# A change to a kernel

A Trainium2 kernel in raw Bass. Each change is traced through the code before it is run; then its result is given, and at the end why.

## The inputs

The reference program's inputs, by name, type and shape:

~~~text
L0_attn_x: float32 [4, 2048, 512]
L0_attn_ln_g: float32 [512]
L0_attn_ln_b: float32 [512]
L0_attn_W_qkv: float32 [512, 1536]
L0_attn_b_qkv: float32 [1536]
L0_attn_W_gate: float32 [512, 512]
L0_attn_b_gate: float32 [512]
L0_attn_W_proj: float32 [512, 512]
L0_attn_b_proj: float32 [512]
L0_ffn_U1: float32 [512, 128]
L0_ffn_V1: float32 [128, 2048]
L0_ffn_b1: float32 [2048]
L0_ffn_U2: float32 [2048, 128]
L0_ffn_V2: float32 [128, 512]
L0_ffn_b2: float32 [512]
~~~

## The kernel

This version passes the check below. Parts that the changes do not touch are left out, as marked.

~~~python
import concourse.bass as bass
from concourse import mybir
from contextlib import ExitStack
F32 = mybir.dt.float32
F32R = mybir.dt.float32r
ALU = mybir.AluOpType
ACT = mybir.ActivationFunctionType
AX = mybir.AxisListType
P = 128
BATCHES = 4
SEQ = 2048
DM = 512
HEAD = 32
DFF = 2048
RANK = 128
KT = DM // P
HPG = P // HEAD
FT = DFF // P
PAIRS = FT // 2
CHUNKS = BATCHES * SEQ // P
POSITIONS = SEQ // P
GROUP = 2 * P
# ... lines 23 to 25 left out
class Chunk:
    def __init__(self, p, off):
        self.p, self.off = p, off
        self.slot = off % 4
        self.half = off % 2
        m = 4 * p + off if isinstance(p, int) else None
        self.exists = m is None or 0 <= m < CHUNKS
        self.first = m is not None and m < BATCHES
        self.row = (p + off // 4) * P
    def done(self, per=1, i=1):
        return self.p * (4 * per) + (per * self.off + i)
    def dmas(self):
        return self.p * 16 + 16 * (self.off // 4 + 1)
class Group:
    def __init__(self, p, off):
        self.p, self.off = p, off
        g = 2 * p + off if isinstance(p, int) else None
        self.exists = g is None or 0 <= g < GROUPS
    def done(self, per=1, i=1):
        return self.p * (2 * per) + (per * self.off + i)
    def chunk(self, a):
        return Chunk(self.p, 2 * self.off + a)
# ... lines 48 to 51 left out
def is_last(p):
    return isinstance(p, int) and p == POSITIONS
# ... lines 54 to 63 left out
def block_kernel(nc, x, ln_g, ln_b, w_qkv, b_qkv, w_gate, b_gate, w_proj, b_proj,
                 u1, v1, b1, u2, v2, b2, out, carry_dram):
    ctx = ExitStack()
    with ctx:
        def sb(name, shape, dt=F32):
            return ctx.enter_context(nc.sbuf_tensor(name, shape, dt))
        def sb_over(name, over, shape, dt):
            with nc.sbuf_tensor(name, shape, F32) as first:
                pass
            return first, sb(over, shape, dt)
# ... lines 74 to 79 left out
        u2_hi, u2_lo = sb("u2_hi", [P, FT, RANK], F32R), sb("u2_lo", [P, FT, RANK], F32R)
        v2_hi, v2_lo = sb("v2_hi", [P, DM], F32R), sb("v2_lo", [P, DM], F32R)
        GATE, KEY, QUERY, VALUE = range(4)
        bias = sb("bias", [P, 4, DM])
        bias_proj = sb("bias_proj", [P, DM])
        bias_out = sb("bias_out", [P, DM])
        cols = sb("cols", [P, FT + 2 * KT])
        b1_cols, g_cols, lnb_cols = cols[:, 0:FT], cols[:, FT:FT + KT], cols[:, FT + KT:FT + 2 * KT]
        causal_r = sb("causal", [P, P], F32R)
        causal = causal_r[:, :].bitcast(F32)
        ident = sb("ident", [P, P])
        minus_half, eps_col = sb("minus_half", [P, 1]), sb("eps_col", [P, 1])
        xs = sb("xs", [P, 4, DM])
        x1s = sb("x1s", [P, 4, DM])
        zs = sb("zs", [P, DM])
        gate = sb("gate", [P, DM])
# ... lines 96 to 104 stand in the diff
        small = sb("small", [P, 4, 6])
        stats1, moments1 = sb("stats1", [P, 6]), sb("moments1", [P, 2])
        small1 = sb("small1", [P, 2])
# ... lines 108 to 119 stand in the diff
        h_hi = sb("h_hi", [P, 2, 2 * GROUP], F32R)
        h_full, h_lo = sb_over("h_full", "h_lo", [P, 2, 2 * GROUP], F32R)
        lnb_wide = probs[:, 0, :].rearrange("p (k n) -> p k n", k=KT)
        def bank(name):
            return ctx.enter_context(nc.psum_tensor(name, [P, DM], F32))
        ps_a = bank("ps_a")
        ps_b = bank("ps_b")
        ps_t = bank("ps_t")
        ps_c = bank("ps_c")
# ... lines 129 to 143 stand in the diff
        s = {n: sem(n) for n in names}
        x_in = [sem(f"x_in{i}") for i in range(4)]
        stored = [sem(f"stored{i}") for i in range(4)]
        carry_out = [sem(f"carry_out{i}") for i in range(4)]
        stage_in = [sem(f"stage_in{i}") for i in range(6)]
        wq_v = w_qkv.rearrange("(k p) n -> k p n", p=P)
        wg_v = w_gate.rearrange("(k p) n -> k p n", p=P)
        tiles = [(wg_v[k, :, :], wx_hi[:, k, GATE, :], wx_lo[:, k, GATE, :], None, None) for k in range(KT)]
        for group, third in ((KEY, 1), (QUERY, 0), (VALUE, 2)):
            tiles += [(wq_v[k, :, third * DM:(third + 1) * DM], wx_hi[:, k, group, :],
# ... lines 154 to 156 left out
        flat = "p k n -> p (k n)"
        tiles.append((u1.rearrange("(k p) n -> p k n", p=P), u1_hi[:, :, :].rearrange(flat),
                      u1_lo[:, :, :].rearrange(flat), None, None))
# ... lines 160 to 179 left out
        def _(sp):
            def load_x(c):
                if not c.exists:
                    return
                wait(sp, s["x1_steps"], Chunk(c.p, c.off - 4).done(3, 1))
                sp.dma_start(xs[:, c.slot, :], x[c.slot, bass.ds(c.row, P), :]).then_inc(x_in[c.slot], 16)
            def store(c):
                sp.wait_ge(s["result_ready"], c.done())
                sp.dma_start(out[c.slot, bass.ds(c.row, P), :], x1s[:, c.slot, :]).then_inc(stored[c.slot], 16)
# ... lines 189 to 193 left out
            def load_tiles(ts):
                for t in ts:
                    src, slot = tiles[t][0], stage(t)
                    if t >= 6:
                        sp.wait_ge(s["stage_lo"], t - 5)
                        used = sum(w <= t - 6 for w in with_bias)
                        if used:
                            sp.wait_ge(s["stage_bias"], used)
# ... lines 202 to 209 left out
            def step(p, b):
# ... lines 211 to 218 left out
                if c.exists:
                    sp.wait_ge(s["den_steps"], c.done(6, 2))
                    sp.dma_start(carry_dram[c.slot:c.slot + 1, :], key_sums[P - 1:P, :])\
                        .then_inc(carry_out[c.slot], 16)
                after = Chunk(p, b + 1)
                if after.exists and not after.first:
                    sp.wait_ge(carry_out[c.slot], c.dmas())
# ... lines 226 to 233 left out
        def _(pool):
            E = nc.gpsimd
            E.memset(causal, 1.0).then_inc(s["consts_pool"], 1)
            E.memset(ident[:, :], 0.0).then_inc(s["consts_pool"], 1)
            E.memset(minus_half[:, :], -0.5).then_inc(s["consts_pool"], 1)
            E.memset(eps_col[:, :], EPS).then_inc(s["consts_pool"], 1)
            E.memset(probs[:, 0, :], 1.0).then_inc(s["consts_pool"], 1)
            pool.wait_ge(s["consts_pool"], 5)
            E.affine_select(out=causal_r[:, :], in_=causal, compare_op=ALU.is_ge, fill=0.0, base=0,
                            pattern=[[1, P]], channel_multiplier=-1).then_inc(s["consts_pool"], 1)
            E.affine_select(out=ident[:, :], in_=ident[:, :], compare_op=ALU.not_equal, fill=1.0, base=0,
                            pattern=[[-1, P]], channel_multiplier=1).then_inc(s["consts_pool"], 1)
            pool.wait_ge(s["cols_ready"], 1)
            for k in range(KT):
                E.tensor_scalar(lnb_wide[:, k, :], lnb_wide[:, k, :], lnb_cols[:, k:k + 1], 0.0,
                                ALU.mult, ALU.add).then_inc(s["wide"], 1)
            def tiny(out_, a, b, op, sem_):
                E.tensor_tensor(out_, a, b, op).then_inc(sem_, 1)
            def small_stats(c):
# ... lines 253 to 256 left out
                wait(pool, s["value_ready"], Chunk(c.p, c.off - 4).done())
# ... lines 258 to 268 left out
            def add_bias(c):
                if c.exists:
                    pool.wait_ge(s["z_ready"], c.done())
                    E.tensor_tensor(xs[:, c.slot, :], xs[:, c.slot, :], bias_proj[:, :], ALU.add)\
                        .then_inc(s["xb_ready"], 1)
            pool.wait_ge(s["consts_pool"], 7)
# ... lines 275 to 278 left out
            def h_tail(g, i):
                pool.wait_ge(s["h_hi_ready"], g.done(PAIRS, i + 1))
                E.tensor_tensor(h_lo[:, i % 2, :], h_full[:, i % 2, :], h_hi[:, i % 2, :].bitcast(F32),
                                ALU.subtract).then_inc(s["h_lo_ready"], 1)
            def step(p, b):
                n, c, d = Chunk(p, b), Chunk(p, b - 1), Chunk(p, b - 2)
                ffn = Group(p, (b - 3) // 2) if b % 2 else Group(p, (b - 4) // 2)
                pairs = range(4) if b % 2 else range(4, 8)
                if d.exists:
# ... lines 288 to 313 stand in the diff
                    E.tensor_tensor(keys[:, n.half, :], keys[:, n.half, :], eps_wide, ALU.add)\
                        .then_inc(s["key_ready"], 1)
                    pool.wait_ge(s["query_steps"], n.done(3, 3))
                    E.tensor_tensor(queries[:, :], queries[:, :], eps_wide, ALU.add)\
                        .then_inc(s["query_ready"], 1)
                if ffn.exists and not is_last(p):
                    if b % 2:
                        h_tail(ffn, pairs[0])
                    h_tail(ffn, pairs[1])
                add_bias(Chunk(p, b + 1))
                if n.exists:
                    pool.wait_ge(s["key_hi_ready"], n.done())
                    E.tensor_tensor(key_lo[:, :], keys[:, n.half, :], key_hi[:, :].bitcast(F32),
                                    ALU.subtract).then_inc(s["key_lo_ready"], 1)
                if ffn.exists and not is_last(p):
                    h_tail(ffn, pairs[2])
                    h_tail(ffn, pairs[3])
                if c.exists:
                    pool.wait_ge(s["x1_steps"], c.done(3, 3))
                    wait(pool, s["z1_ready"], d.done())
                    tiny(small1[:, 0:1], moments1[:, 1:2], eps_col[:, :], ALU.add, s["x1_small"])
                    pool.wait_ge(s["x1_small"], c.done(2, 1))
# ... lines 336 to 339 left out
        def _(act):
# ... lines 341 to 343 left out
            act.wait_ge(s["vectors_turned"], 1)
            E.activation(cols[:, :], ps_q[:, 0:FT + 2 * KT], ACT.Copy).then_inc(s["cols_ready"], 1)
            act.wait_ge(s["cols_ready"], 1)
# ... lines 347 to 351 left out
            def tile_heads(ts):
                for t in ts:
# ... lines 354 to 356 left out
                    E.activation(hi, stage(t), ACT.Copy, scale=scale).then_inc(s["stage_hi"], 1)
# ... lines 358 to 361 left out
            for group, third in ((KEY, 1), (QUERY, 0), (VALUE, 2)):
                act.dma_start(bias[:, group, :], b_row[:, third * DM:(third + 1) * DM].broadcast_to([P, DM]))\
                    .then_inc(s["biases"], 16)
            tile_heads(range(6, FIRST))
            act.dma_start(bias_proj[:, :], b_proj.rearrange("(a n) -> a n", a=1).broadcast_to([P, DM]))\
                .then_inc(s["late_biases"], 16)
            act.dma_start(bias_out[:, :], b2.rearrange("(a n) -> a n", a=1).broadcast_to([P, DM]))\
                .then_inc(s["late_biases"], 16)
            def gelu(g, i):
                act.wait_ge(s["h_done"], g.done(PAIRS, i + 1))
                for a in range(2):
                    last = E.activation(h_full[:, i % 2, a * GROUP:(a + 1) * GROUP],
# ... lines 374 to 386 stand in the diff
                    E.activation(gate[:, :], gate[:, :], ACT.Sigmoid, accum_out=gate_sum[:, :])\
                        .then_inc(s["gate_sig"], 1)
                if isinstance(p, int) and 4 * p + b == 0:
                    tile_heads(early_tiles)
                if d.exists:
                    act.wait_ge(s["tx_done"], d.done())
                    E.activation(x1t_hi[:, :, d.half * P:(d.half + 1) * P],
# ... lines 394 to 428 stand in the diff
                        .then_inc(s["ot_hi_ready"], 1)
# ... lines 430 to 435 stand in the diff
                if isinstance(p, int) and 4 * p + b < 3:
                    tile_heads(late_tiles[b])
            steps(act, step)
        @block.vector
        def _(dve):
            E = nc.vector
            def x_stats_wait(c):
                if c.exists:
                    dve.wait_ge(x_in[c.slot], c.dmas())
                    wait(dve, s["x_small"], Chunk(c.p, c.off - 4).done(6, 6))
            def x_stats(c):
                if c.exists:
                    E.bn_stats(stats[:, c.slot, :], xs[:, c.slot, :]).then_inc(s["x_stats"], 1)
            def x_moments(c):
                if c.exists:
                    E.bn_aggr(moments[:, c.slot, :], stats[:, c.slot, :]).then_inc(s["x_stats"], 1)
            def x_norm(c):
                if c.exists:
                    dve.wait_ge(s["x_small"], c.done(6, 2))
                    before = Chunk(c.p, c.off - 3)
                    if before.exists:
# ... lines 457 to 465 stand in the diff
                x_stats(Chunk(0, m))
                dve.wait_ge(s["x_stats"], 2 * m + 1)
                x_moments(Chunk(0, m))
            first_stats(0)
            x_norm(Chunk(0, 0))
            dve.wait_ge(s["cols_ready"], 1)
            def z_tail(c):
                if c.exists:
                    dve.wait_ge(s["zt_hi_ready"], c.done())
                    E.tensor_tensor(zt_lo[:, :, :].rearrange(flat), ps_t[:, :],
                                    zt_hi[:, :, :].rearrange(flat).bitcast(F32), ALU.subtract)\
                        .then_inc(s["zt_ready"], 1)
            def tile_tails(ts):
                for t in ts:
                    _, hi, lo, k, _ = tiles[t]
                    dve.wait_ge(s["stage_hi"], t + 1)
                    if k is None:
                        E.tensor_tensor(lo, stage(t), hi.bitcast(F32), ALU.subtract)\
                            .then_inc(s["stage_lo"], 1)
                    else:
                        E.scalar_tensor_tensor(out=lo, in0=stage(t), scalar=g_cols[:, k:k + 1],
                                               in1=hi.bitcast(F32), op0=ALU.mult, op1=ALU.subtract)\
                            .then_inc(s["stage_lo"], 1)
# ... lines 489 to 494 left out
            for i, group in enumerate(bias_order):
                dve.wait_ge(s["stage_bias"], KT * (i + 1))
                ps = bias_banks[i]
                E.tensor_tensor(bias[:, group, :], ps[:, :], bias[:, group, :], ALU.add)\
                    .then_inc(s["bias_ready"], 1)
            dve.wait_ge(s["bias_ready"], 3)
            def squared_relu(n, done, chain, ps, group, dst, between=lambda: None):
                dve.wait_ge(done, n.done())
                E.scalar_tensor_tensor(out=dst, in0=ps[:, :], scalar=small[:, n.slot, 4:5],
                                       in1=bias[:, group, :], op0=ALU.mult, op1=ALU.add).then_inc(chain, 1)
                dve.wait_ge(chain, n.done(3, 1))
                E.scalar_tensor_tensor(out=dst, in0=dst, scalar=gate_scale[:, 1:2], in1=gate[:, :],
                                       op0=ALU.mult, op1=ALU.mult).then_inc(chain, 1)
                between()
# ... lines 509 to 522 stand in the diff
                pairs = range(4) if b % 2 else range(4, 8)
                finishing = is_last(p)
                def x1t_tail():
                    if d.exists:
                        dve.wait_ge(s["x1t_hi_ready"], d.done())
                        part = slice(d.half * P, (d.half + 1) * P)
                        E.tensor_tensor(x1t_lo[:, :, part], ps_t[:, :].rearrange("p (k n) -> p k n", k=KT),
                                        x1t_hi[:, :, part].bitcast(F32), ALU.subtract).then_inc(s["x1t_ready"], 1)
                if n.exists:
                    dve.wait_ge(s["gate_done"], n.done())
                    E.tensor_tensor(gate[:, :], ps_b[:, :], bias[:, GATE, :], ALU.add)\
                        .then_inc(s["gate_evac"], 1)
                    dve.wait_ge(s["gate_sig"], n.done())
                    E.tensor_scalar(gate_scale[:, 0:1], gate_sum[:, :], 1.0 / DM, EPS, ALU.mult, ALU.add)\
# ... lines 537 to 540 left out
                    dve.wait_ge(s["x_small"], n.done(6, 6))
                    squared_relu(n, s["key_done"], s["key_steps"], ps_a, KEY, keys[:, n.half, :],
# ... lines 543 to 545 left out
                if b % 2:
                    g = Group(p, (b - 5) // 2)
                    for a in range(2):
                        if g.exists:
                            r = g.chunk(a)
                            ps = (ps_c, ps_d)[a]
                            dve.wait_ge(s["result_done"], g.done(2, a + 1))
                            dve.wait_ge(s["x1b_ready"], r.done())
                            E.tensor_tensor(x1s[:, r.slot, :], ps[:, :], x1s[:, r.slot, :], ALU.add)\
                                .then_inc(s["result_ready"], 1)
                if n.exists:
                    if c.exists:
# ... lines 558 to 574 stand in the diff
                                           scalar=small[:, n.slot, 4:5], in1=bias[:, VALUE, :],
# ... lines 576 to 595 stand in the diff
                        mine = state_bd[q, c.slot, :, q]
                        new = ps_c[:, :].rearrange("p (k n) -> p k n", k=KT)[q, :, q]
                        last = E.tensor_tensor(mine, new, mine, ALU.add)
                    last.then_inc(s["state_ready"], 1)
                    dve.wait_ge(s["ot_hi_ready"], c.done())
# ... lines 601 to 611 stand in the diff
                    if c.exists:
                        dve.wait_ge(carry_out[c.slot], c.dmas())
                    if n.first:
                        E.tensor_copy(key_sums[:, :], ps_b[:, :]).then_inc(den_steps, 1)
                    else:
                        dve.wait_ge(s["carry_in"], Chunk(n.p, n.off - 4).done(16, 16))
                        E.tensor_tensor(key_sums[:, :], ps_b[:, :], key_sums[:, :], ALU.add).then_inc(den_steps, 1)
                    dve.wait_ge(den_steps, n.done(6, 1))
                    dve.wait_ge(s["query_ready"], n.done())
                    E.tensor_tensor(gate[:, :], key_sums[:, :], queries[:, :], ALU.mult).then_inc(den_steps, 1)
                    dve.wait_ge(den_steps, n.done(6, 2))
                    E.tensor_reduce(den[:, 0, :], gate[:, :].rearrange("p (h d) -> p h d", d=HEAD), AX.X,
                                    ALU.add).then_inc(den_steps, 1)
                    dve.wait_ge(den_steps, n.done(6, 3))
                    E.tensor_scalar(den[:, 1, :], den[:, 0, :], EPS, None, ALU.add).then_inc(den_steps, 1)
                    dve.wait_ge(den_steps, n.done(6, 4))
                    E.reciprocal(den[:, 2, :], den[:, 1, :]).then_inc(den_steps, 1)
                    dve.wait_ge(den_steps, n.done(6, 5))
                    by_head = queries[:, :].rearrange("p (h d) -> p h d", d=HEAD)
                    E.tensor_tensor(by_head, by_head, den[:, 2, :].unsqueeze(2).broadcast_to([P, NH, HEAD]),
                                    ALU.mult).then_inc(den_steps, 1)
                if c.exists:
                    dve.wait_ge(s["y_done"], c.done())
                    dve.wait_ge(s["xb_ready"], c.done())
                    before = Chunk(c.p, c.off - 4)
                    if before.exists:
                        dve.wait_ge(stored[c.slot], before.dmas())
                    E.tensor_tensor(x1s[:, c.slot, :], ps_a[:, :], xs[:, c.slot, :], ALU.add)\
                        .then_inc(s["x1_steps"], 1)
                    dve.wait_ge(s["x1_steps"], c.done(3, 1))
                    E.bn_stats(stats1[:, :], x1s[:, c.slot, :]).then_inc(s["x1_steps"], 1)
                    dve.wait_ge(s["x1_steps"], c.done(3, 2))
                    wait(dve, s["x1_small"], d.done(2, 2))
# ... lines 645 to 647 left out
                if c.exists:
                    E.bn_aggr(moments1[:, :], stats1[:, :]).then_inc(s["x1_steps"], 1)
                if ahead.exists:
                    dve.wait_ge(s["x_stats"], ahead.done(2, 1))
                if c.exists:
                    dve.wait_ge(s["x1_small"], c.done(2, 2))
# ... lines 654 to 658 left out
                    E.tensor_scalar(zs[:, :], x1s[:, c.slot, :], moments1[:, 0:1], small1[:, 1:2],
                                    ALU.subtract, ALU.mult).then_inc(s["z1_ready"], 1)
# ... lines 661 to 669 left out
        def _(pe):
            E = nc.tensor
            def product(ps, weights, moving, start=True, stop=True):
                last = len(weights) - 1
                for i, ((wh, wl), (mh, ml)) in enumerate(zip(weights, moving)):
                    E.matmul(ps, wh, mh, start=start and i == 0, stop=False)
                    E.matmul(ps, wh, ml, start=False, stop=False)
                    mm = E.matmul(ps, wl, mh, start=False, stop=stop and i == last)
                return mm
            def transpose4(src, done):
                for k in range(KT):
                    mm = E.transpose(ps_t[:, k * P:(k + 1) * P], src[:, k * P:(k + 1) * P], ident[:, :])
                mm.then_inc(done, 1)
# ... lines 683 to 686 left out
            pe.wait_ge(s["consts_pool"], 7)
            rows = FT + 2 * KT
            E.transpose(ps_q[:, 0:rows], vector_rows, ident[0:rows, 0:rows]).then_inc(s["vectors_turned"], 1)
            def bias_products(i):
                if i == 0:
                    pe.wait_ge(s["wide"], KT)
                for t in with_bias[KT * i:KT * (i + 1)]:
                    k = tiles[t][3]
                    pe.wait_ge(stage_in[t % 6], 16 * (t // 6 + 1))
                    E.matmul(bias_banks[i][:, :], lnb_wide[:, k, :], stage(t), start=k == 0, stop=k == KT - 1)\
                        .then_inc(s["stage_bias"], 1)
            def tz(c):
                if not c.exists:
                    return
# ... lines 701 to 707 stand in the diff
            def h_pair(g, i):
                if i == 0:
                    pe.wait_ge(s["pt_ready"], g.done())
                if i >= 2:
                    pe.wait_ge(s["h_full_ready"], g.done(PAIRS, i - 1))
                else:
                    wait(pe, s["h_full_ready"], Group(g.p, g.off - 1).done(PAIRS, PAIRS - 1 + i))
                for a in range(2):
                    j = 2 * i + a
                    mm = product(ps_h[i % 2][:, a * GROUP:(a + 1) * GROUP], [(v1_hi[:, j, :], v1_lo[:, j, :])],
                                 [(pt_hi[:, :], pt_lo[:, :])])
                mm.then_inc(s["h_done"], 1)
            def q_pair(g, i):
                pe.wait_ge(s["h_lo_ready"], g.done(PAIRS, i + 1))
                if i == 0:
                    wait(pe, s["qt_ready"], Group(g.p, g.off - 1).done())
                cols = [slice(a * GROUP, (a + 1) * GROUP) for a in range(2)]
                mm = product(ps_q[:, 0:GROUP], [(u2_hi[:, 2 * i + a, :], u2_lo[:, 2 * i + a, :]) for a in range(2)],
                             [(h_hi[:, i % 2, q], h_lo[:, i % 2, q]) for q in cols],
                             start=i == 0, stop=i == PAIRS - 1)
                if i == PAIRS - 1:
                    mm.then_inc(s["qacc_done"], 1)
            def step(p, b):
                n, c, d = Chunk(p, b), Chunk(p, b - 1), Chunk(p, b - 2)
                ffn = Group(p, (b - 3) // 2) if b % 2 else Group(p, (b - 4) // 2)
                result = Group(p, (b - 5) // 2) if b % 2 else None
                pairs = range(4) if b % 2 else range(4, 8)
                if n.exists:
                    pe.wait_ge(s["zt_ready"], n.done())
                    if c.exists:
                        pe.wait_ge(s["den_steps"], c.done(6, 1))
                    else:
                        bias_products(1)
                        pe.wait_ge(s["stage_lo"], KT)
                    project(GATE, ps_b, s["gate_done"])
                    if not c.exists:
                        bias_products(2)
                        pe.wait_ge(s["stage_lo"], 2 * KT)
                if c.exists:
                    pe.wait_ge(s["den_steps"], c.done(6, 6))
# ... lines 748 to 754 stand in the diff
                        pe.wait_ge(s["x1_steps"], d.done(3, 1))
                    project(KEY, ps_a, s["key_done"])
                    if not c.exists:
                        pe.wait_ge(s["stage_lo"], FIRST)
                if d.exists:
                    pe.wait_ge(s["z1_ready"], d.done())
# ... lines 761 to 767 stand in the diff
                    for a in range(2):
                        cols = slice(a * P, (a + 1) * P)
# ... lines 770 to 776 stand in the diff
                            .then_inc(s["result_done"], 1)
                if n.exists:
                    pe.wait_ge(s["gate_evac"], n.done())
                    project(QUERY, ps_b, s["query_done"])
                if c.exists:
                    if d.exists:
                        pe.wait_ge(s["x1t_ready"], d.done())
                    else:
                        pe.wait_ge(s["query_t_ready"], c.done())
                    pe.wait_ge(s["key_ready"], c.done())
                    transpose4(keys[:, c.half, :], s["tk_done"])
                if b % 2 and ffn.exists:
                    if isinstance(p, int) and p == 0:
                        pe.wait_ge(s["stage_lo"], len(tiles))
                    pe.wait_ge(s["x1t_ready"], d.done())
                    pe.wait_ge(s["state_ready"], d.done())
                    if result.exists:
                        pe.wait_ge(s["result_ready"], result.chunk(0).done())
                    product(ps_c[:, 0:GROUP], [(u1_hi[:, k, :], u1_lo[:, k, :]) for k in range(KT)],
                            [(x1t_hi[:, k, :], x1t_lo[:, k, :]) for k in range(KT)]).then_inc(s["p_done"], 1)
                if ffn.exists and b % 2 == 0:
                    h_pair(ffn, pairs[0])
                if n.exists:
                    pe.wait_ge(s["key_steps"], n.done(3, 1))
                    project(VALUE, ps_a, s["value_done"])
                if ffn.exists and b % 2:
                    h_pair(ffn, pairs[0])
                if ffn.exists:
                    h_pair(ffn, pairs[1])
                if c.exists:
                    if n.exists:
                        pe.wait_ge(s["query_steps"], n.done(3, 1))
                    else:
# ... lines 810 to 879 stand in the diff
                    q_pair(ffn, pairs[2])
                if n.exists:
                    if c.exists:
                        pe.wait_ge(s["ot_ready"], c.done())
                    pe.wait_ge(s["key_lo_ready"], n.done())
                    E.matmul(ps_b[:, :], causal_r[:, :], key_hi[:, :], start=True, stop=False)
                    E.matmul(ps_b[:, :], causal_r[:, :], key_lo[:, :], start=False, stop=True)\
                        .then_inc(s["sums_done"], 1)
                if c.exists:
                    if c.first:
                        pe.wait_ge(s["stage_lo"], FIRST + KT)
                    pe.wait_ge(s["ot_ready"], c.done())
                    if n.exists:
                        pe.wait_ge(s["value_ready"], n.done())
                    elif d.exists:
                        pe.wait_ge(s["x1_steps"], d.done(3, 1))
# ... lines 896 to 919 left out
~~~

## The check

Each version is built for the chip and then run in the instruction-level simulator with its race detector on. The run must end, and the outputs must be finite and agree with the reference within bounds. A version can fail by a data race, a semaphore race, a deadlock, NaN or inf, wrong values, a read of memory that it has not written, or a refusal by the build. The simulator fills memory that was never written with NaN and refuses most reads of bytes that still belong to an earlier tile.

## Change 1, to the kernel above

~~~diff
--- before.py
+++ after.py
@@ -96,9 +96,7 @@
         keys = sb("keys", [P, 2, DM])
         values = sb("values", [P, 2, DM])
         queries = sb("queries", [P, DM])
-        query_t, key_hi = sb_over("query_t", "key_hi", [P, DM], F32R)
-        query_t = query_t[:, :].rearrange("p (k n) -> p k n", k=KT)
-        key_lo = sb("key_lo", [P, DM], F32R)
+        key_hi, key_lo = sb("key_hi", [P, DM], F32R), sb("key_lo", [P, DM], F32R)
         key_sums = sb("key_sums", [P, DM])
         vector_rows = gate[0:FT + 2 * KT, 0:P]
         stats, moments = sb("stats", [P, 4, 6]), sb("moments", [P, 4, 2])
@@ -108,12 +106,10 @@
         gate_sum, gate_scale = sb("gate_sum", [P, 1]), sb("gate_scale", [P, 2])
         den = sb("den", [P, 3, NH])
         zt_hi, zt_lo = sb("zt_hi", [P, KT, P], F32R), sb("zt_lo", [P, KT, P], F32R)
-        key_t_hi, key_t_lo = sb("key_t_hi", [P, KT, P], F32R), sb("key_t_lo", [P, KT, P], F32R)
-        ot_hi, ot_lo = key_t_hi, key_t_lo
-        query_bd_hi = sb("query_bd_hi", [P, KT, HPG, P], F32R)
-        query_bd_lo = sb("query_bd_lo", [P, KT, HPG, P], F32R)
+        query_t, key_t = sb("query_t", [P, KT, P]), sb("key_t", [P, KT, P])
+        ot_hi, ot_lo = sb("ot_hi", [P, KT, P], F32R), sb("ot_lo", [P, KT, P], F32R)
         state_bd = sb("state_bd", [P, 4, KT, P])
-        probs = sb("probs", [P, 2, HPG * P])
+        probs = sb("probs", [P, HPG, KT * P])
         x1t_hi, x1t_lo = sb("x1t_hi", [P, KT, GROUP], F32R), sb("x1t_lo", [P, KT, GROUP], F32R)
         pt_hi, pt_lo = sb("pt_hi", [P, GROUP], F32R), sb("pt_lo", [P, GROUP], F32R)
         qt_hi, qt_lo = pt_hi, pt_lo
@@ -129,15 +125,15 @@
         ps_d = bank("ps_d")
         ps_h = [bank("ps_h0"), bank("ps_h1")]
         ps_q = bank("ps_q")
-        names = """vectors_turned cols_ready stage_hi stage_lo stage_bias consts_pool state_zero query_zero
+        ps_scores = [ps_c, ps_d, ps_t, ps_a]
+        names = """vectors_turned cols_ready stage_hi stage_lo stage_bias consts_pool state_zero
             biases late_biases vectors wide bias_ready
             x_stats x_small z_ready xb_ready tz_done zt_hi_ready zt_ready
             gate_done gate_evac gate_sig gate_scale_ready
             key_done key_steps key_ready key_hi_ready key_lo_ready
             query_done query_steps query_ready value_done value_ready
-            sums_done den_steps tk_done key_t_hi_ready key_t_ready tq_done query_t_ready
-            query_bd_hi_ready query_bd_ready
-            scores_done earlier_done probs_ready state_done state_ready ot_done ot_hi_ready ot_ready
+            sums_done den_steps tk_done key_t_ready tq_done query_t_ready
+            scores_done probs_ready state_done state_ready ot_done ot_hi_ready ot_ready
             y_done x1_steps x1_small z1_ready x1b_ready tx_done x1t_hi_ready x1t_ready
             p_done pt_hi_ready pt_ready h_done h_full_ready h_hi_ready h_lo_ready
             qacc_done qt_hi_ready qt_ready result_done result_ready carry_in""".split()
@@ -288,26 +284,6 @@
                     pool.wait_ge(s["z1_ready"], d.done())
                     E.tensor_tensor(x1s[:, d.slot, :], x1s[:, d.slot, :], bias_out[:, :], ALU.add)\
                         .then_inc(s["x1b_ready"], 1)
-                if c.exists:
-                    if c.first:
-                        pool.wait_ge(s["query_zero"], 2)
-                    if d.exists:
-                        pool.wait_ge(s["x1b_ready"], d.done())
-                    if Chunk(p, b + 1).exists:
-                        pool.wait_ge(s["x_small"], Chunk(p, b + 1).done(6, 6))
-                    elif n.exists:
-                        pool.wait_ge(s["x1_small"], d.done(2, 2))
-                    for j in range(HPG):
-                        rows = slice(HEAD * j, HEAD * (j + 1))
-                        pool.wait_ge(s["query_bd_hi_ready"], c.done(HPG, j + 1))
-                        if j:
-                            pool.wait_ge(s["query_bd_ready"], c.done(HPG, j))
-                        E.tensor_tensor(query_bd_lo[rows, :, j, :], query_t[rows, :, :],
-                                        query_bd_hi[rows, :, j, :].bitcast(F32), ALU.subtract)\
-                            .then_inc(s["query_bd_ready"], 1)
-                    pool.wait_ge(s["query_bd_ready"], c.done(HPG, HPG))
-                if ffn.exists and b % 2 == 0 and not is_last(p):
-                    h_tail(ffn, pairs[0])
                 if n.exists:
                     eps_wide = eps_col[:, :].broadcast_to([P, DM])
                     pool.wait_ge(s["key_steps"], n.done(3, 3))
@@ -374,13 +350,16 @@
                                         ps_h[i % 2][:, a * GROUP:(a + 1) * GROUP], ACT.Gelu_apprx_tanh,
                                         bias=b1_cols[:, 2 * i + a:2 * i + a + 1])
                 last.then_inc(s["h_full_ready"], 1)
+            def h_head(g, i):
+                act.wait_ge(s["h_full_ready"], g.done(PAIRS, i + 1))
+                E.activation(h_hi[:, i % 2, :], h_full[:, i % 2, :], ACT.Copy).then_inc(s["h_hi_ready"], 1)
             def step(p, b):
                 n, c, d = Chunk(p, b), Chunk(p, b - 1), Chunk(p, b - 2)
                 ffn = Group(p, (b - 3) // 2) if b % 2 else Group(p, (b - 4) // 2)
                 pairs = range(4) if b % 2 else range(4, 8)
                 if c.exists:
                     act.wait_ge(s["tq_done"], c.done())
-                    E.activation(query_t.rearrange(flat), ps_t[:, :], ACT.Copy)\
+                    E.activation(query_t[:, :, :].rearrange(flat), ps_t[:, :], ACT.Copy)\
                         .then_inc(s["query_t_ready"], 1)
                 if n.exists:
                     act.wait_ge(s["gate_evac"], n.done())
@@ -394,35 +373,27 @@
                                  ps_t[:, :].rearrange("p (k n) -> p k n", k=KT), ACT.Copy)\
                         .then_inc(s["x1t_hi_ready"], 1)
                 if c.exists:
-                    if c.first:
-                        act.wait_ge(s["query_zero"], 2)
-                    act.wait_ge(s["query_t_ready"], c.done())
-                    for j in range(HPG):
-                        rows = slice(HEAD * j, HEAD * (j + 1))
-                        E.activation(query_bd_hi[rows, :, j, :], query_t[rows, :, :], ACT.Copy)\
-                            .then_inc(s["query_bd_hi_ready"], 1)
-                if c.exists:
                     act.wait_ge(s["tk_done"], c.done())
-                    E.activation(key_t_hi[:, :, :].rearrange(flat), ps_t[:, :], ACT.Copy)\
-                        .then_inc(s["key_t_hi_ready"], 1)
+                    E.activation(key_t[:, :, :].rearrange(flat), ps_t[:, :], ACT.Copy)\
+                        .then_inc(s["key_t_ready"], 1)
                 if b % 2 and ffn.exists:
                     act.wait_ge(s["p_done"], ffn.done())
                     E.activation(pt_hi[:, :], ps_c[:, 0:GROUP], ACT.Copy).then_inc(s["pt_hi_ready"], 1)
                 if ffn.exists and b % 2 == 0:
                     gelu(ffn, pairs[0])
+                    h_head(ffn, pairs[0])
                 if ffn.exists and b % 2:
                     gelu(ffn, pairs[0])
+                    h_head(ffn, pairs[0])
                 if ffn.exists:
                     gelu(ffn, pairs[1])
+                    h_head(ffn, pairs[1])
                 if n.exists:
                     act.wait_ge(s["key_ready"], n.done())
-                    if c.exists:
-                        if not c.first:
-                            act.wait_ge(s["earlier_done"], Chunk(c.p, c.off - 4).done())
-                        act.wait_ge(s["query_bd_ready"], c.done(HPG, HPG))
                     E.activation(key_hi[:, :], keys[:, n.half, :], ACT.Copy).then_inc(s["key_hi_ready"], 1)
                 if ffn.exists:
                     gelu(ffn, pairs[2])
+                    h_head(ffn, pairs[2])
                 if c.exists:
                     act.wait_ge(s["ot_done"], c.done())
                     E.activation(ot_hi[:, :, :].rearrange(flat), ps_b[:, :], ACT.Copy)\
@@ -430,6 +401,7 @@
                 z_head(Chunk(p, b + 1))
                 if ffn.exists:
                     gelu(ffn, pairs[3])
+                    h_head(ffn, pairs[3])
                     if b % 2 == 0:
                         act.wait_ge(s["qacc_done"], ffn.done())
                         E.activation(qt_hi[:, :], ps_q[:, 0:GROUP], ACT.Copy).then_inc(s["qt_hi_ready"], 1)
@@ -457,9 +429,6 @@
                         dve.wait_ge(s["tx_done"], before.done())
                     E.tensor_scalar(zs[:, :], xs[:, c.slot, :], moments[:, c.slot, 0:1], small[:, c.slot, 1:2],
                                     ALU.subtract, ALU.mult).then_inc(s["z_ready"], 1)
-            for half in (query_bd_hi, query_bd_lo):
-                E.memset(half[:, :, :, :].rearrange("p k j n -> p (k j n)").bitcast(F32), 0.0)\
-                    .then_inc(s["query_zero"], 1)
             E.memset(state_bd[:, :, :, :].rearrange("p b k n -> p (b k n)"), 0.0).then_inc(s["state_zero"], 1)
             def first_stats(m):
                 x_stats_wait(Chunk(0, m))
@@ -509,14 +478,11 @@
                 dve.wait_ge(chain, n.done(3, 2))
                 E.scalar_tensor_tensor(out=dst, in0=dst, scalar=0.0, in1=dst, op0=ALU.max, op1=ALU.mult)\
                     .then_inc(chain, 1)
-            def h_head(g, i, tail=False):
-                dve.wait_ge(s["h_full_ready"], g.done(PAIRS, i + 1))
-                E.tensor_copy(h_hi[:, i % 2, :], h_full[:, i % 2, :]).then_inc(s["h_hi_ready"], 1)
-                if tail:
-                    dve.wait_ge(s["h_hi_ready"], g.done(PAIRS, i + 1))
-                    dve.wait_ge(s["h_lo_ready"], g.done(PAIRS, i))
-                    E.tensor_tensor(h_lo[:, i % 2, :], h_full[:, i % 2, :], h_hi[:, i % 2, :].bitcast(F32),
-                                    ALU.subtract).then_inc(s["h_lo_ready"], 1)
+            def h_tail(g, i):
+                dve.wait_ge(s["h_hi_ready"], g.done(PAIRS, i + 1))
+                dve.wait_ge(s["h_lo_ready"], g.done(PAIRS, i))
+                E.tensor_tensor(h_lo[:, i % 2, :], h_full[:, i % 2, :], h_hi[:, i % 2, :].bitcast(F32),
+                                ALU.subtract).then_inc(s["h_lo_ready"], 1)
             def step(p, b):
                 n, c, d = Chunk(p, b), Chunk(p, b - 1), Chunk(p, b - 2)
                 ffn = Group(p, (b - 3) // 2) if b % 2 else Group(p, (b - 4) // 2)
@@ -558,17 +524,12 @@
                         dve.wait_ge(s["tq_done"], c.done())
                     squared_relu(n, s["query_done"], s["query_steps"], ps_b, QUERY, queries[:, :])
                 x_norm(Chunk(p, b + 1))
-                if c.exists:
-                    dve.wait_ge(s["key_t_hi_ready"], c.done())
-                    E.tensor_tensor(key_t_lo[:, :, :].rearrange(flat), ps_t[:, :],
-                                    key_t_hi[:, :, :].rearrange(flat).bitcast(F32), ALU.subtract)\
-                        .then_inc(s["key_t_ready"], 1)
                 if b % 2 and ffn.exists:
                     dve.wait_ge(s["pt_hi_ready"], ffn.done())
                     E.tensor_tensor(pt_lo[:, :], ps_c[:, 0:GROUP], pt_hi[:, :].bitcast(F32), ALU.subtract)\
                         .then_inc(s["pt_ready"], 1)
-                if ffn.exists and b % 2 == 0:
-                    h_head(ffn, pairs[0], finishing)
+                if ffn.exists and b % 2 == 0 and finishing:
+                    h_tail(ffn, pairs[0])
                 if n.exists:
                     dve.wait_ge(s["value_done"], n.done())
                     E.scalar_tensor_tensor(out=values[:, n.half, :], in0=ps_a[:, :],
@@ -576,20 +537,19 @@
                                            op0=ALU.mult, op1=ALU.add).then_inc(s["value_ready"], 1)
                 if isinstance(p, int) and 4 * p + b == 0:
                     tile_tails(early_tiles)
-                if ffn.exists and b % 2:
-                    h_head(ffn, pairs[0], finishing)
-                if ffn.exists:
-                    h_head(ffn, pairs[1], finishing)
-                if c.exists:
-                    for ft in range(KT):
-                        ps = (ps_c, ps_d)[ft % 2]
-                        dve.wait_ge(s["scores_done"], c.done(KT, ft + 1))
-                        E.tensor_tensor(probs[:, ft % 2, :].rearrange("p (j t) -> p j t", j=HPG),
-                                        ps[:, :].rearrange("p (j t) -> p j t", j=HPG),
-                                        causal.unsqueeze(1).broadcast_to([P, HPG, P]), ALU.mult)\
+                if ffn.exists and finishing:
+                    if b % 2:
+                        h_tail(ffn, pairs[0])
+                    h_tail(ffn, pairs[1])
+                if c.exists:
+                    dve.wait_ge(s["scores_done"], c.done())
+                    for j in range(HPG):
+                        E.tensor_tensor(probs[:, j, :].rearrange("p (k t) -> p k t", k=KT),
+                                        ps_scores[j][:, :].rearrange("p (k t) -> p k t", k=KT),
+                                        causal.unsqueeze(1).broadcast_to([P, KT, P]), ALU.mult)\
                             .then_inc(s["probs_ready"], 1)
-                        if ft == 2 and ffn.exists:
-                            h_head(ffn, pairs[2], finishing)
+                    if ffn.exists and finishing:
+                        h_tail(ffn, pairs[2])
                     dve.wait_ge(s["state_done"], c.done())
                     for j in range(HPG):
                         q = slice(HEAD * j, HEAD * (j + 1))
@@ -601,11 +561,11 @@
                     E.tensor_tensor(ot_lo[:, :, :].rearrange(flat), ps_b[:, :],
                                     ot_hi[:, :, :].rearrange(flat).bitcast(F32), ALU.subtract)\
                         .then_inc(s["ot_ready"], 1)
-                elif ffn.exists:
-                    h_head(ffn, pairs[2], finishing)
+                elif ffn.exists and finishing:
+                    h_tail(ffn, pairs[2])
                 z_tail(Chunk(p, b + 1))
-                if ffn.exists:
-                    h_head(ffn, pairs[3], finishing)
+                if ffn.exists and finishing:
+                    h_tail(ffn, pairs[3])
                 if n.exists:
                     den_steps = s["den_steps"]
                     dve.wait_ge(s["sums_done"], n.done())
@@ -701,7 +661,7 @@
                 pe.wait_ge(s["z_ready"], c.done())
                 before = Chunk(c.p, c.off - 2)
                 if before.exists:
-                    pe.wait_ge(s["key_t_ready"], before.done())
+                    pe.wait_ge(s["probs_ready"], before.done(HPG, HPG))
                 transpose4(zs, s["tz_done"])
             tz(Chunk(0, 0))
             bias_products(0)
@@ -748,7 +708,7 @@
                     if n.exists:
                         pe.wait_ge(s["zt_ready"], n.done())
                     else:
-                        pe.wait_ge(s["key_t_ready"], d.done())
+                        pe.wait_ge(s["probs_ready"], d.done(HPG, HPG))
                     transpose4(queries, s["tq_done"])
                 if n.exists:
                     if d.exists:
@@ -761,7 +721,7 @@
                     if c.exists:
                         pe.wait_ge(s["query_t_ready"], c.done())
                     else:
-                        pe.wait_ge(s["key_t_ready"], d.done())
+                        pe.wait_ge(s["probs_ready"], d.done(HPG, HPG))
                     transpose4(zs, s["tx_done"])
                 if result is not None and result.exists:
                     pe.wait_ge(s["qt_ready"], result.done())
@@ -770,7 +730,7 @@
                         ps = (ps_c, ps_d)[a]
                         before = d if d.exists else Chunk(0, CHUNKS - 1)
                         if a:
-                            pe.wait_ge(s["probs_ready"], before.done(KT, KT))
+                            pe.wait_ge(s["probs_ready"], before.done(HPG, 2))
                         else:
                             pe.wait_ge(s["state_ready"], before.done())
                         product(ps[:, :], [(qt_hi[:, cols], qt_lo[:, cols])], [(v2_hi[:, :], v2_lo[:, :])])\
@@ -810,70 +770,53 @@
                         pe.wait_ge(s["den_steps"], c.done(6, 1))
                     if not c.first:
                         pe.wait_ge(s["state_ready"], Chunk(c.p, c.off - 4).done())
-                    def earlier(fts):
-                        if not c.first:
-                            for ft in fts:
-                                mm = E.matmul(ps_b[:, ft * P:(ft + 1) * P], state_bd[:, c.slot, ft, :],
-                                              query_t[:, ft, :], start=ft == 0, stop=False,
-                                              skip_group_check=True)
-                                if ft == KT - 1:
-                                    mm.then_inc(s["earlier_done"], 1)
-                    def scores(ft):
-                        ps = (ps_c, ps_d)[ft % 2]
-                        if ft >= 2:
-                            pe.wait_ge(s["probs_ready"], c.done(KT, ft - 1))
-                        else:
-                            if result is not None and result.exists:
-                                pe.wait_ge(s["result_ready"], result.chunk(ft).done())
-                            if b % 2 and ffn.exists and ft == 0:
-                                pe.wait_ge(s["pt_ready"], ffn.done())
-                            if d.exists:
-                                if ft == 0:
-                                    pe.wait_ge(s["state_ready"], d.done())
-                                else:
-                                    pe.wait_ge(s["probs_ready"], d.done(KT, KT))
-                        product(ps[:, :], [(key_t_hi[:, ft, :], key_t_lo[:, ft, :])],
-                                [(query_bd_hi[:, ft, :, :].rearrange("p j t -> p (j t)"),
-                                  query_bd_lo[:, ft, :, :].rearrange("p j t -> p (j t)"))])\
-                            .then_inc(s["scores_done"], 1)
-                    def mix(ft):
-                        pe.wait_ge(s["probs_ready"], c.done(KT, ft + 1))
+                    if not c.first:
+                        for ft in range(KT):
+                            E.matmul(ps_b[:, ft * P:(ft + 1) * P], state_bd[:, c.slot, ft, :],
+                                     query_t[:, ft, :], start=ft == 0, stop=False, skip_group_check=True)
+                    pe.wait_ge(s["key_t_ready"], c.done())
+                    if result is not None and result.exists:
+                        pe.wait_ge(s["result_ready"], result.chunk(1).done())
+                    if b % 2 and ffn.exists:
+                        pe.wait_ge(s["pt_ready"], ffn.done())
+                    if d.exists:
+                        pe.wait_ge(s["state_ready"], d.done())
+                        pe.wait_ge(s["probs_ready"], d.done(HPG, HPG))
+                    if n.exists:
+                        pe.wait_ge(s["value_ready"], n.done())
+                    elif d.exists:
+                        pe.wait_ge(s["x1_steps"], d.done(3, 1))
+                    for ft in range(KT):
                         for j in range(HPG):
-                            h = ft * HPG + j
-                            mm = E.matmul(ps_b[HEAD * j:HEAD * (j + 1), ft * P:(ft + 1) * P],
-                                          values[:, c.half, h * HEAD:(h + 1) * HEAD],
-                                          probs[:, ft % 2, j * P:(j + 1) * P],
-                                          start=c.first and ft == 0, stop=True,
-                                          tile_position=(0, HEAD * j), skip_group_check=True)
-                        return mm
-                    earlier((0, 1))
-                    pe.wait_ge(s["query_bd_ready"], c.done(HPG, HPG))
-                    pe.wait_ge(s["key_t_ready"], c.done())
-                    scores(0)
-                    scores(1)
-                    earlier((2, 3))
-                    pe.wait_ge(s["value_ready"], c.done())
+                            rows = slice(HEAD * j, HEAD * (j + 1))
+                            mm = E.matmul(ps_scores[j][:, ft * P:(ft + 1) * P], key_t[rows, ft, :],
+                                          query_t[rows, ft, :], start=True, stop=True,
+                                          tile_position=(HEAD * j, 0))
+                    mm.then_inc(s["scores_done"], 1)
                 if ffn.exists:
                     q_pair(ffn, pairs[0])
-                if c.exists:
-                    mix(0)
-                    mix(1)
-                if ffn.exists:
                     h_pair(ffn, pairs[2])
                 if c.exists:
-                    scores(2)
-                    scores(3)
-                if ffn.exists:
-                    q_pair(ffn, pairs[1])
-                if c.exists:
-                    pe.wait_ge(s["probs_ready"], c.done(KT, 3))
+                    pe.wait_ge(s["value_ready"], c.done())
+                    pe.wait_ge(s["probs_ready"], c.done(HPG, 1))
                     for ft in range(KT):
                         cols = slice(ft * P, (ft + 1) * P)
                         mm = E.matmul(ps_c[:, cols], keys[:, c.half, cols], values[:, c.half, cols],
                                       start=True, stop=True)
                     mm.then_inc(s["state_done"], 1)
-                    mix(2)
-                    mix(3).then_inc(s["ot_done"], 1)
+                if ffn.exists:
+                    q_pair(ffn, pairs[1])
+                if c.exists:
+                    pe.wait_ge(s["probs_ready"], c.done(HPG, HPG))
+                    for ft in range(KT):
+                        for j in range(HPG):
+                            h = ft * HPG + j
+                            mm = E.matmul(ps_b[HEAD * j:HEAD * (j + 1), ft * P:(ft + 1) * P],
+                                          values[:, c.half, h * HEAD:(h + 1) * HEAD],
+                                          probs[:, j, ft * P:(ft + 1) * P],
+                                          start=c.first and ft == 0, stop=True,
+                                          tile_position=(0, HEAD * j), skip_group_check=True)
+                    mm.then_inc(s["ot_done"], 1)
                 tz(Chunk(p, b + 1))
                 if ffn.exists:
                     h_pair(ffn, pairs[3])
~~~

### Trace

1. The hunks in order.
 - `key_t` (F32) replaces `key_t_hi/lo`. `ot_hi/lo` get their own space. `query_bd_hi/lo` go. `probs` becomes [P, 4, 512].
 - Names: `ps_scores = [ps_c, ps_d, ps_t, ps_a]`. The semaphores `query_zero`, `query_bd_*`, `earlier_done` and `key_t_hi_ready` go.
 - Pool: the `query_bd_lo` block goes, and so does `if ffn.exists and b % 2 == 0 and not is_last(p): h_tail(ffn, pairs[0])`.
 - ACT: `h_head` is added after each `gelu`. `key_t` is copied whole. The `query_bd_hi` copies and the waits before `key_hi` go.
 - DVE: the memsets go. `h_head` becomes `h_tail`, used only when `finishing`. The causal mask runs over four banks.
 - PE: `tz`, `tq` and `tx` wait on `probs_ready`. The second result product waits on `probs_ready` (HPG, 2). Scores, state and mix are rewritten.

2. Space. `query_bd_hi/lo` were 4*4*128*4 = 8192 bytes each, so 16384 go. `probs` grows by 4096, from 4096 to 8192. `query_t` and `key_t` add 4096, and `ot_hi/lo` take what `key_t_hi/lo` had. The total falls. `lnb_wide` uses `probs[:, 0, :]`, still 512 wide, so its rearrangement by k=4 still holds.

3. Are the score operands legal? `key_t[rows, ft, :]` and `query_t[rows, ft, :]` start at partitions 0, 32, 64 and 96, which match `tile_position=(HEAD * j, 0)`. Both are F32. The output is 128 columns of one bank. The Trainium skill (PSUM) warns that different row tiles may not write one bank at once. Row tile j always writes `ps_scores[j]`, so the four banks differ.

4. Is each score bank free?
 - ps_c and ps_d: PE waits `result_ready` for `chunk(1)`, `pt_ready`, `state_ready` of d, and `probs_ready` of d at (4, 4).
 - ps_t: `key_t_ready` of c covers the ACT read of the key transpose. `x1t_ready` of d was awaited before that transpose.
 - ps_a: `value_ready` of n, or `x1_steps` of d (3, 1).
 Afterwards `tz(b+1)` has `before` = b-1 = c and waits for `probs_ready` 4 of 4 before it rewrites ps_t. The state product waits for `probs_ready` (4, 1), after DVE has read ps_c. These close.

5. Does the wait for `value_ready` of n close a circle? DVE reaches `values` after the key, query, `x_norm` and `pt_lo` work. Of PE these need, among others, the key and query projections, `tq_done` of c, `tx_done` of d, `p_done` and `value_done`, all issued by PE before the scores. The DVE mask comes after `values`. No circle appears.

6. Is `key_hi` safe without its old waits? `query_t` no longer shares its bytes. The last readers are the `sums_done` matmuls of the previous chunk, earlier on PE than the key projection of n, and `key_ready` of n follows that projection. The skill states that matmuls complete in program order. Closed.

7. `h_full` and `h_lo` share bytes through `sb_over`. Can `gelu(i+2)` overwrite `h_lo` of pair i too early? It waits for `h_done` of pair i+2. PE issues `q_pair(i)` before `h_pair(i+2)`: `q_pair(pairs[0])` stands before `h_pair(ffn, pairs[2])`, and `q_pair(pairs[1])` before `h_pair(pairs[3])`. ACT's `h_head(i+2)` then follows its own gelu through `h_full_ready`. Closed.

8. Who now produces every `h_lo_ready`? Each group needs 8 increments, since `q_pair(g, i)` waits `g.done(PAIRS, i + 1)`. First trip: p = 0, b = 3, Group(0, 0), pairs 0 to 3. The pool runs `if b % 2: h_tail(ffn, pairs[0])`, then pairs[1], [2] and [3]. The count is 4.

9. Next trip: p = 1, b = 0, Group(1, -2), that is g = 0, with done(8, i) = 16 - 16 + i = i. The pairs are 4 to 7 and `is_last(1)` is false. The pool's remaining code guards pairs[0] with `if b % 2:`, which is false, so it runs `h_tail` for 5, 6 and 7 only. The call for even b was in the removed hunk. DVE has `if ffn.exists and b % 2 == 0 and finishing`, and its other tails are under `finishing` too, which is false here. So pair 4 has no tail on any engine.

10. Could the left-out pool lines supply it? They are the same in both versions, and the old calls already made exactly 8 per group; a ninth would have broken the count of the passing kernel. The sum is now 7 for group 0.

11. The counts by hand. ACT does gelu and head for 4 and then 5; `h_pair(4)` and `h_pair(5)` precede the scores on PE. The pool's `h_tail(5)` waits `h_hi_ready` >= 6 and raises `h_lo_ready` to 5. PE's `q_pair(4)` waits for 5 and passes, although `h_lo[:, 0]` still holds the gelu output. That is a wrong but finite and ordered read: the pool's wait on `h_hi_ready` 6 follows ACT's gelu of pair 4. PE then issues `h_pair(6)`; ACT and the pool handle 6, so the count is 6 and `q_pair(5)` passes. `h_pair(7)` and tail 7 give 7, enough for `q_pair(6)`.

12. `q_pair(7)` waits for 8. Can a later increment supply it? The next would be the tail of group 1, pair 0. It needs `h_hi_ready` 9, which ACT makes only in a later step. ACT in this step stops at `act.wait_ge(s["qacc_done"], ffn.done())`, and `qacc_done` is incremented only by `q_pair` with i == PAIRS - 1, that is 7. PE waits for the pool, the pool for ACT, and ACT for PE. The circle is closed on every schedule.

13. Does a race or a bad value come first? The premature `q_pair(4)` has ordered accesses: gelu(4) before it through the pool, and gelu(6) after it through `h_pair(6)`. `h_lo_ready` is raised here by the pool alone, in its own order. The wrong sum never reaches an output, because the run cannot go past group 0.

14. Weighing. The new four-bank scores hold up. The lost `h_tail` for the first pair of even steps leaves `h_lo_ready` at 7 of 8, and the stop follows at p = 1, b = 0. The wrong value in `q_pair(4)` ranks behind it, since the check never gets to compare. The forecast is a hang.

Verdict before the run: it deadlocks (chance of passing: 3 in 100).

### Result

The version read memory that it had not written, or went out of bounds.

~~~text
RuntimeError: Attempt to read data for sbuf tensor h_lo (id: 59) accessed memory that's potentially conflicting with
  - h_full (line 71, 
~~~

## Trying a fix

Steps 9 and 11 found it: the read of `h_lo` (id 59) that the cut message refuses is `q_pair(4)`, over bytes still held by `h_full` (allocated at line 71). The check stops there, before the predicted hang. The pool needs the tail on both parities; DVE already has both.

~~~diff
--- before.py
+++ after.py
@@ -294,6 +294,5 @@
                         .then_inc(s["query_ready"], 1)
                 if ffn.exists and not is_last(p):
-                    if b % 2:
-                        h_tail(ffn, pairs[0])
+                    h_tail(ffn, pairs[0])
                     h_tail(ffn, pairs[1])
                 add_bias(Chunk(p, b + 1))
~~~

Each group regains eight `h_lo_ready` increments, and `q_pair(4)` then reads a written `h_lo`. The tail follows `key_ready` and `query_ready`, as on odd steps; its own wait needs only `h_pair(4)` and ACT's `h_head`, both ahead of anything that waits for this tail, so no circle appears. Space is unchanged. The last position keeps its DVE tails. The remaining risk is a fault in the new four-bank scores or in left-out lines, which the early stop may have hidden. Chance of passing: 84 in 100.

The patched version passed the check.

The run confirms that dropping `if b % 2:` removes the refused read and lets the kernel finish with right values; the patched version was not run on a chip. It cures the fault. It gives up an earlier place for the even-step tail, which now stands behind both `eps_wide` additions. "Each group regains eight" is too wide: groups 30 and 31 kept eight, as their pairs 4 to 7 have the DVE's `finishing` tails.

## Why change 1 failed

A count lets a reader through on its value, whichever tail raised it. Pairs 0 to 3 bring `h_lo_ready` to 4, and pair 5's tail, which writes slot 1, supplies the 5 for which `q_pair(4)` waits. Slot 0 then still belongs to the gelu output, and the check refuses such a read whether or not it is ordered.

Before the change, the pool's call under `b % 2 == 0 and not is_last(p)` wrote slot 0 first. By the code a chip would be harmed: the product takes the full value for the residual, and the count of 7 would then block `q_pair(7)` (not run).

The trace in hindsight. Steps 8 to 12 found the missing tail and the counts hold. The judgement goes astray at step 11, with "a wrong but finite and ordered read". The words are true of the order and the data, but the step asked nothing more and so let the read pass. Step 7 had already noted that `h_full` and `h_lo` share bytes, and the check refuses most reads of bytes that still belong to an earlier tile, this matmul's among them, so the read is itself the failure.

Steps 13 and 14 carry this on, ranking the read behind the hang "since the check never gets to compare". No comparison is needed: `q_pair(4)` comes before `q_pair(7)` on PE, so the read is met first. The `sb_over` line and the wait value 5 showed this before the run. The hang of step 12 follows from the printed counts but was never reached (not run). The patched version has neither fault, since the pool's tail for `pairs[0]` now runs on even steps too and brings the count to 8.

To carry over. When a change moves or drops a write to a tensor that shares bytes with another name, check whether a later increment of the same counter lets the reader through. If it does, and the other name was the last to write the bytes that are read, rank that refused read ahead of any hang the short count causes later.
